# A change to a kernel

A Trainium2 kernel in raw Bass. Each change is traced through the code before it is run; then its result is given, and at the end why.

## The inputs

From the reference program:

~~~python
kernel_name = 'mk_gnn_resnorm_d1_gnn_r8_74b01e'
_drawn_inputs = setup_inputs
def setup_inputs(seed: int=0):
    np.random.seed(seed)
    _w = jnp.asarray
    def _rec_inputs():
        import jax
        import jax.numpy as jnp
        _gk = jax.random.key(seed)
        x = -8.776e-05 + 1 * jax.random.normal(jax.random.fold_in(_gk, 1), (6250, 256), jnp.float32)
        src = jax.random.randint(jax.random.fold_in(_gk, 2), (100000,), 0, 6250, jnp.int32)
        dst = jax.random.randint(jax.random.fold_in(_gk, 3), (100000,), 0, 6250, jnp.int32)
        _o = jnp.argsort(dst, stable=True)
        src = src[_o]
        dst = dst[_o]
        edge_type_16 = jax.random.randint(jax.random.fold_in(_gk, 12), (100000,), 0, 16, jnp.int32)
        edge_weight1 = jax.random.uniform(jax.random.fold_in(_gk, 13), (100000, 1), jnp.float32, 0.0, 0.999998)
        return (x, src, dst, edge_type_16, edge_weight1)
    x, src, dst, edge_type_16, edge_weight1 = _rec_inputs()
    def _L0_gnn_setup():
        import jax, jax.numpy as jnp
        import numpy as np
        N_NODES = 2500
        N_EDGES = 40000
        NUM_RELS = 16
        IN_FEAT = 256
        OUT_FEAT = 256
        key = jax.random.key(seed)
        k_h, k_w, k_n, k_s, k_d, k_r = jax.random.split(key, 6)
        h = jax.random.normal(k_h, (N_NODES, IN_FEAT), dtype=jnp.float32)
        weight = jax.random.normal(k_w, (NUM_RELS, IN_FEAT, OUT_FEAT), dtype=jnp.float32)
        norm = jax.random.uniform(k_n, (N_EDGES, 1), dtype=jnp.float32)
        src = jax.random.randint(k_s, (N_EDGES,), 0, N_NODES, dtype=jnp.int32)
        dst = jax.random.randint(k_d, (N_EDGES,), 0, N_NODES, dtype=jnp.int32)
        rel_type = jax.random.randint(k_r, (N_EDGES,), 0, NUM_RELS, dtype=jnp.int32)
        return {'h': h, 'weight': weight, 'norm': norm, 'src': src, 'dst': dst, 'rel_type': rel_type}
    _L0_gnn_all = _L0_gnn_setup()
    _L0_gnn_in = {k: v for k, v in _L0_gnn_all.items() if k in ('weight',)}
    del _L0_gnn_all
    return {'x': x, 'src': src, 'dst': dst, 'edge_type_16': edge_type_16, 'edge_weight1': edge_weight1, 'L0_gnn_weight': _L0_gnn_in['weight']}
def setup_inputs(seed=0):
    import zlib
    import numpy as np
    out = dict(_drawn_inputs(seed))
    spreads = {}
    factors = {}
    for name, (base, spread) in spreads.items():
        noise = np.random.default_rng([zlib.crc32(name.encode()), seed]).standard_normal(out[name].shape)
        drawn = base * np.exp(spread * noise) if base else spread * noise
        out[name] = jnp.asarray(drawn.astype(out[name].dtype))
    for name, factor in factors.items():
        out[name] = (out[name] * factor).astype(out[name].dtype)
    return out
~~~

## The kernel

This version passes the check below. Parts that the changes do not touch are left out, as marked.

~~~python
import concourse.bass as bass
from concourse import mybir
from contextlib import ExitStack
P = 128
EPS = 1e-5
BLOCK = 14
SEG = (3, 3, 4, 4)
def after(eng, sem, value):
    if not isinstance(value, int) or value > 0:
        eng.wait_ge(sem, value)
def resnorm_gnn(nc, x_cols, weight, src_lanes, rel_lanes, dst_lanes, norm_lanes,
                dst_blocks, out):
    f32, f32r, i32, bf16 = mybir.dt.float32, mybir.dt.float32r, mybir.dt.int32, mybir.dt.bfloat16
    ALU, ACT, AX = mybir.AluOpType, mybir.ActivationFunctionType, mybir.AxisListType
    NODES, F = out.shape
    RELS = 2 * weight.shape[0]
    TILES = x_cols.shape[1] // P
    HALVES = F // P
    PAIRS = RELS // 2
    STAGES = len(SEG)
    STAGE_RELS = RELS // STAGES
    STAGE_PAIRS = PAIRS // STAGES
    STAGE_ROWS = TILES * P * STAGE_RELS
    REL_BITS = STAGE_RELS.bit_length() - 1
    CHUNKS = src_lanes.shape[1]
    BLOCKS = CHUNKS // BLOCK
    SEG_START = [sum(SEG[:s]) for s in range(STAGES + 1)]
    GMAX = max(SEG)
    GROUPS = STAGES * BLOCKS
    RING = 4
# ... lines 31 to 37 stand in the diff
    SORT_BATCHES = BLOCKS // BATCH_BLOCKS
    VCOLS = VALUES * BLOCK
    SLICE = 8
    SCOLS = SLICE * STAGES * BLOCK
    BATCH = 4
    BATCHES = TILES // BATCH
# ... lines 44 to 50 stand in the diff
    first_dram = nc.dram_tensor("first_dram", [BLOCKS, 1], i32).ap()
# ... lines 52 to 68 stand in the diff
            return ctx.enter_context(nc.sbuf_tensor(name, shape, dt))
        def sem(name):
            return ctx.enter_context(nc.semaphore(name))
        w_split = sb("w_split", [P, 2, PAIRS, HALVES, 2 * F], f32r)
        stage = sb("stage", [P, XRING, TROW], f32)
        x_raw = sb("x_raw", [P, XRING, HALVES, P], f32)
        x_split = sb("x_split", [P, XRING, 2, HALVES, P], f32r)
        rows = sb("rows", [P, RING * GMAX, F], f32)
        w_raw = rows[:, :, :].rearrange("p (a s) (h n) -> p a (s h n)", a=4, h=2)
        W_RING = 4
        val = rows[:, :, :].rearrange("p s f -> p (s f)").bitcast(bf16)[:, 0:CHUNKS * VALUES].rearrange(
            "p (b v c) -> p b v c", v=VALUES, c=BLOCK)
        msg = sb("msg", [P, 2, 2, GMAX, F], f32r)
        onehot = sb("onehot", [P, 2, GMAX, P], f32r)
        acc = sb("acc", [P, HALVES, (TILES + 1) * P], f32)
        PAD = RING * GMAX
        row_s = sb("row_s", [P, CHUNKS + PAD], i32)
        norm_s = sb("norm_s", [P, CHUNKS + PAD], f32)
        off_s = sb("off_s", [P, CHUNKS + PAD], f32)
# ... lines 88 to 92 left out
        window_base = sb("window_base", [P, TILES], f32)
        ident = sb("ident", [P, P], f32)
        first_all = sb("first_all", [P, BLOCKS], i32)
        span = sb("span", [BLOCKS, 3], i32)
        further_col = sb("further_col", [BLOCKS, 1], i32)
# ... lines 98 to 116 left out
        def part(k, dt=f32, n=1):
# ... lines 118 to 126 left out
        lane_each = part(2, bf16, 2)[:, 0:P * BLOCK].rearrange("p (n c) -> p n c", c=BLOCK)
        slot_each = part(2, bf16, 2)[:, P * BLOCK:(P + BLOCK) * BLOCK].rearrange("p (s c) -> p s c", c=BLOCK)
        moved = part(4, n=VALUES).rearrange("p (b v c) -> p b v c", v=VALUES, c=BLOCK)
        high_f, packed_i, mlow_i, mdst_f, mnorm_f = part(11), part(12, i32), part(13, i32), part(14), part(15)
        dst_g = flat[0:BLOCKS, 13 * CHUNKS:13 * CHUNKS + BLOCK * P].bitcast(i32)
        hot = lane_hot[:, :, :, :].rearrange("p a n c -> p (a n c)")[:, 0:BLOCKS * STAGES * BLOCK].rearrange(
            "p (b q c) -> p b q c", q=STAGES, c=BLOCK)
# ... lines 134 to 139 left out
        psum = ctx.enter_context(nc.psum_tensor("psum", [P, 8, 2 * F], f32))
        bank = [psum[:, k, :] for k in range(8)]
        SUM_BANKS = 4
        w_in = [sem(f"w_in{k}") for k in range(W_RING)]
        x_in = [sem(f"x_in{b}") for b in range(XRING)]
        stored = [sem(f"stored{b}") for b in range(XRING)]
        gathered = [sem(f"gathered{b}") for b in range(RING * GMAX)]
        w_hi_done, w_lo_done = sem("w_hi_done"), sem("w_lo_done")
        x_hi_done, x_lo_done = sem("x_hi_done"), sem("x_lo_done")
# ... lines 149 to 155 stand in the diff
        placed_done, permuted, moved_done, sorted_done = sem("placed_done"), sem("permuted"), sem("moved_done"), sem("sorted_done")
        row_now_done, norm_now_done, off_now_done = sem("row_now_done"), sem("norm_now_done"), sem("off_now_done")
        pool_passed = sem("pool_passed")
        hi_done, lo_done = sem("hi_done"), sem("lo_done")
        dst_rel_done = sem("dst_rel_done")
        onehot_first, onehot_more = sem("onehot_first"), sem("onehot_more")
        sum_first, sum_more = sem("sum_first"), sem("sum_more")
        all_added, acc_done, turned = sem("all_added"), sem("acc_done"), sem("turned")
        stats_done, aggr_done, std_done, rstd_done = sem("stats_done"), sem("aggr_done"), sem("std_done"), sem("rstd_done")
        shift_done, stats_seen = sem("shift_done"), sem("stats_seen")
        norm_dve, norm_act = sem("norm_dve"), sem("norm_act")
        out_done = [sem("out_done0"), sem("out_done1")]
        block = ctx.enter_context(nc.Block())
        def col(t, i, n=1):
            return t[:, bass.ds(i, n)]
        def chunk(s, beta, j=0):
            return BLOCKS * SEG_START[s] + SEG[s] * beta + j
        def gather_uses(s, u, it, j):
            per_round = ROUND_GROUPS // RING
            return sum(ROUNDS * per_round for n in SEG[:s] if n > j) + per_round * it + u // RING
        @block.sync
# ... lines 177 to 203 stand in the diff
                    sp.wait_ge(w_lo_done, k - W_RING + 1)
# ... lines 205 to 211 stand in the diff
            sp.wait_ge(span_out, 32)
            sp.dma_start(first_all[:, :], first_dram.rearrange("g a -> a g").to_broadcast([P, BLOCKS])).then_inc(ranges_in, 16)
# ... lines 214 to 230 stand in the diff
                sp.dma_start(out[bass.ds(q * BATCH * P, BATCH * P), :].rearrange("(t p) f -> p t f", p=P),
                             out_sb[:, b * BATCH:(b + 1) * BATCH, :]).then_inc(out_done[b], 16)
            with sp.Fori(0, BATCHES // 2) as i:
                store_out(2 * i, 0)
                store_out(2 * i + 1, 1)
            sp.wait_ge(norm_dve, (BATCH // 2) * BATCHES + 1)
            sp.dma_start(out[(TILES - 1) * P:NODES, :], out_sb[0:LAST, 0, :]).then_inc(out_done[0], 16)
            sp.wait_ge(out_done[0], 16 * (BATCHES // 2 + 1))
            sp.wait_ge(out_done[1], 16 * (BATCHES // 2))
        @block.gpsimd
        def _(pool):
# ... lines 242 to 249 left out
            for s in range(STAGES):
                pool.memset(need[:, s:s + 1], float(SEG_START[s + 1] * P if s + 1 < STAGES else 0)).then_inc(consts, 1)
            pool.iota(slot_b[:, :], pattern=[[1, BLOCK]], base=0, channel_multiplier=0,
# ... lines 253 to 257 left out
            pool.iota(window_base[:, :], pattern=[[P, TILES]], base=0, channel_multiplier=0,
                      allow_small_or_imprecise_dtypes=True).then_inc(consts, 1)
            pool.memset(eps[:, :], EPS).then_inc(consts, 1)
            pool.memset(row_s[:, CHUNKS:], 0).then_inc(consts, 1)
            pool.memset(norm_s[:, CHUNKS:], 0.0).then_inc(consts, 1)
            pool.memset(off_s[:, CHUNKS:], 0.0).then_inc(consts, 1)
            def split_rest(m, b):
                pool.wait_ge(x_hi_done, m + 1)
# ... lines 266 to 285 stand in the diff
            def gather(s, it, u, stages):
                beta = ROUND_GROUPS * it + u
                after(pool, lo_done, BLOCKS * s + beta - RING + 1)
                pool.wait_ge(row_now_done, BLOCKS * s + beta + 1)
                pool.sem_inc(pool_passed, 1)
                for j in range(SEG[s]):
                    k = (u % RING) * GMAX + j
                    pool.indirect_dma_start(
                        out=rows[:, k, :], out_offset=None, in_=table[0:stages * STAGE_ROWS, :],
                        in_offset=bass.IndirectOffsetOnAxis(ap=row_now[:, u * GMAX + j:u * GMAX + j + 1], axis=0),
# ... lines 296 to 298 left out
            def segment(s, stages):
                wait_tables(stages - 1)
                if s == 0:
                    for u in range(ROUND_GROUPS):
                        gather(s, 0, u, stages)
                with pool.Fori(1 if s == 0 else 0, ROUNDS) as it:
                    for u in range(ROUND_GROUPS):
# ... lines 306 to 314 left out
        def _(act):
            for dst_t, src_t in ((rel_i, rel_lanes), (src_i, src_lanes), (dst_i, dst_lanes), (norm_f, norm_lanes)):
                act.dma_start(dst_t, src_t[:, :]).then_inc(edges_in, 16)
            act.dma_start(dst_g, dst_blocks[:, :]).then_inc(dst_g_in, 16)
            def split_leading(m, b, used):
                act.wait_ge(x_in[b], 16 * (used + 1))
# ... lines 321 to 345 stand in the diff
                nc.scalar.activation(moved[:, bass.ds(q * BATCH_BLOCKS, BATCH_BLOCKS)].rearrange("p b v c -> p (b v c)"),
                                     bank[SUM_BANKS + b][:, 0:BATCH_BLOCKS * VCOLS], ACT.Copy).then_inc(moved_done, 1)
            with act.Fori(0, 7) as it:
                for half in range(2):
                    transform(1, it, 2 * half)
                    transform(1, it, 2 * half + 1)
                    keep_moved(2 * it + half, half)
            def name_rows(c, r):
                act.copy(row_now[:, r * GMAX:(r + 1) * GMAX], col(row_s, c, GMAX)).then_inc(row_now_done, 1)
                act.copy(norm_now[:, r * GMAX:(r + 1) * GMAX], col(norm_s, c, GMAX)).then_inc(norm_now_done, 1)
                act.copy(off_now[:, r * GMAX:(r + 1) * GMAX], col(off_s, c, GMAX)).then_inc(off_now_done, 1)
            def scale(s, it, u):
                beta = ROUND_GROUPS * it + u
                g = BLOCKS * s + beta
                act.wait_ge(norm_now_done, g + 1)
                act.wait_ge(onehot_first, g + 1)
                for j in range(SEG[s]):
                    k = (u % RING) * GMAX + j
                    act.wait_ge(gathered[k], 16 * (gather_uses(s, u, it, j) + 1))
                    nc.scalar.activation(msg[:, u % 2, 0, j, :], rows[:, k, :], ACT.Copy,
                                         scale=norm_now[:, u * GMAX + j:u * GMAX + j + 1]).then_inc(hi_done, 1)
                if isinstance(beta, int) and beta + RING >= BLOCKS and s + 1 < STAGES:
                    c = chunk(s + 1, beta + RING - BLOCKS)
# ... lines 369 to 397 stand in the diff
                for s in range(STAGES - 1):
                    segment(s, True)
            segment(STAGES - 1, False)
            def normalise(q, b, uses, tiles):
# ... lines 402 to 409 left out
                for t in range(1, BATCH, 2):
                    nc.scalar.activation(out_sb[:, b * BATCH + t, :], bank[b * BATCH + t][:, 0:F], ACT.Identity,
# ... lines 412 to 414 left out
            with act.Fori(1, BATCHES // 2) as i:
# ... lines 416 to 418 left out
        @block.vector
        def _(dve):
            chain = [0]
            def link(instruction):
# ... lines 423 to 430 stand in the diff
                dve.wait_ge(w_hi_done, k + 1)
                nc.vector.tensor_tensor(w_split[:, 1, k].rearrange("p h n -> p (h n)"), w_raw[:, k % W_RING],
                                        w_split[:, 0, k].rearrange("p h n -> p (h n)").bitcast(f32),
                                        ALU.subtract).then_inc(w_lo_done, 1)
            def blocks(t):
                return t.rearrange("p (b c) -> p b c", c=BLOCK)
# ... lines 437 to 440 left out
            link(V.memset(goes_on, 1.0))
            V.memset(goes_on.rearrange("p (b n) -> p b n", n=STAGES * BLOCK)[:, :, 0:1], 0.0)
            link(V.tensor_single_scalar(key_i, rel_i, REL_BITS, ALU.arith_shift_right))
            key_blocks = key_i.rearrange("p (b c) -> p b c", c=BLOCK)
            for q in range(STAGES):
                V.tensor_single_scalar(hot[:, :, q, :], key_blocks, float(q), ALU.is_equal).then_inc(hot_done, 1)
# ... lines 447 to 452 left out
            V.tensor_single_scalar(further_col[:, :], span[:, 2:3], P.bit_length() - 1,
                                   ALU.arith_shift_right).then_inc(span_done, 1)
            link(V.tensor_single_scalar(low_i, rel_i, STAGE_RELS - 1, ALU.bitwise_and))
            link(V.scalar_tensor_tensor(out=srow_i, in0=src_i, scalar=float(STAGE_RELS), in1=low_i,
                                        op0=ALU.mult, op1=ALU.add))
            link(V.scalar_tensor_tensor(out=row_i, in0=key_i, scalar=float(STAGE_ROWS), in1=srow_i,
                                        op0=ALU.mult, op1=ALU.add))
            link(V.tensor_single_scalar(dlow_i, dst_i, P - 1, ALU.bitwise_and))
            link(V.tensor_single_scalar(dhi_i, dst_i, P.bit_length() - 1, ALU.arith_shift_right))
# ... lines 462 to 473 left out
            for i in range(BLOCKS // SLICE):
# ... lines 475 to 482 left out
                link(V.tensor_reduce(pos_f[:, i * SLICE * BLOCK:(i + 1) * SLICE * BLOCK].rearrange("p (b c) -> p b c", c=BLOCK),
                                     ranks.rearrange("p (b q c) -> p b c q", q=STAGES, c=BLOCK), AX.X, ALU.add))
                dve.sem_inc(ranked_done, 1)
            link(V.tensor_reduce(least[:, :], cum[:, :, :].rearrange("p b q -> p q b"), AX.X, ALU.min))
            link(V.tensor_tensor(short[:, :], least[:, :], need[:, :], ALU.is_lt))
            V.tensor_reduce(late[:, :], short[:, :], AX.X, ALU.max).then_inc(late_done, 1)
            link(V.tensor_copy(pos_i, pos_f))
            link(V.tensor_single_scalar(plane_i, pos_i, P - 1, ALU.bitwise_and))
            link(V.tensor_single_scalar(pslot_i, pos_i, P.bit_length() - 1, ALU.arith_shift_right))
            V.tensor_copy(lane_each, lane_b[:, :].rearrange("p (n a) -> p n a", a=1).to_broadcast([P, P, BLOCK]))
            V.tensor_copy(slot_each, slot_b[:, :].rearrange("p (n a) -> p n a", a=1).to_broadcast([P, BLOCK, BLOCK]))
            link(V.tensor_copy(plane_b, plane_i))
            link(V.tensor_copy(pslot_b, pslot_i))
            def place_batch(q):
                after(dve, placed_done, BATCH_BLOCKS * q)
                V.tensor_tensor(slot_hot, col(pslot_b, q * BATCH_BLOCKS * BLOCK, BATCH_BLOCKS * BLOCK).rearrange(
                                    "p (e a c) -> p e a c", a=1, c=BLOCK).to_broadcast([P, BATCH_BLOCKS, BLOCK, BLOCK]),
                                slot_each.rearrange("p (a s) c -> p a s c", a=1).to_broadcast(
                                    [P, BATCH_BLOCKS, BLOCK, BLOCK]),
                                ALU.is_equal).then_inc(slots_done, 1)
                for e in range(BATCH_BLOCKS):
                    n = BATCH_BLOCKS * q + e
                    after(dve, permuted, n - 1)
                    V.tensor_tensor(lane_hot[:, e % 2], col(plane_b, n * BLOCK, BLOCK).rearrange(
                                        "p (a c) -> p a c", a=1).to_broadcast([P, P, BLOCK]),
                                    lane_each, ALU.is_equal).then_inc(lanes_done, 1)
                    dve.wait_ge(slots_done, q + 1)
                    V.tensor_tensor(placed[:, e % 2],
                                    slot_hot[:, e:e + 1].to_broadcast([P, VALUES, BLOCK, BLOCK]),
                                    val[:, bass.ds(n, 1)].rearrange("p b v c -> p (b v) c").rearrange(
                                        "p v (a c) -> p v a c", a=1).to_broadcast([P, VALUES, BLOCK, BLOCK]),
                                    ALU.mult).then_inc(placed_done, 1)
# ... lines 515 to 542 stand in the diff
                V.tensor_tensor(onehot[:, b, 0:n, :],
                                lane[:, :].rearrange("p (a n) -> p a n", a=1).to_broadcast([P, n, P]),
                                offsets.rearrange("p (g a) -> p g a", a=1).to_broadcast([P, n, P]),
                                ALU.is_equal).then_inc(opened, 1)
            def add_window(node, b):
                place = acc[:, :, bass.ds(node, P)]
                V.tensor_tensor(place, place, psum[:, SUM_BANKS + HALVES * b:SUM_BANKS + HALVES * (b + 1), 0:P],
                                ALU.add).then_inc(acc_done, 1)
            def open_group(g, slot, n):
                dve.wait_ge(off_now_done, g + 1)
                lane_is(off_now[:, slot * GMAX:slot * GMAX + n], slot % 2, n, onehot_first)
            def split_group(s, it, u):
                beta = ROUND_GROUPS * it + u
                for j in range(SEG[s]):
                    dve.wait_ge(hi_done, chunk(s, beta, j + 1))
                    k = (u % RING) * GMAX + j
                    split = V.scalar_tensor_tensor(out=msg[:, u % 2, 1, j, :], in0=rows[:, k, :],
                                                   scalar=norm_now[:, u * GMAX + j:u * GMAX + j + 1],
                                                   in1=msg[:, u % 2, 0, j, :].bitcast(f32),
                                                   op0=ALU.mult, op1=ALU.subtract)
                split.then_inc(lo_done, 1)
            def find_group(g):
                node = dve.value_load(first[0:1, bass.ds(g, 1)], min_val=0, max_val=NODES - 1)
                windows = dve.value_load(further[0:1, bass.ds(g, 1)], min_val=0, max_val=TILES - 1)
                return node, windows, dve.snap(more) + g
            def finish_group(g, slot, node, windows, added):
                b = slot % 2
                dve.wait_ge(sum_first, g + 1)
                if not isinstance(g, int) or g > 0:
                    dve.wait_ge(acc_done, added)
                add_window(node, b)
                with dve.If(windows > 0):
                    with dve.Fori(1, windows + 1) as w:
                        V.tensor_scalar(dst_rel[:, :], off_now[:, slot * GMAX:(slot + 1) * GMAX], col(window_base, w),
# ... lines 577 to 584 left out
            def group(s, it, u):
                g = BLOCKS * s + ROUND_GROUPS * it + u
                begins = isinstance(g, int) and g == 0
                if not begins:
                    place = find_group(g - 1)
                split_group(s, it, u)
                if not begins:
                    finish_group(g - 1, (u - 1) % NAMED, *place)
# ... lines 593 to 618 stand in the diff
                for s in range(STAGES - 1):
                    segment(s, True)
            segment(STAGES - 1, False)
            finish_group(GROUPS - 1, NAMED - 1, *find_group(GROUPS - 1))
            dve.wait_ge(acc_done, dve.snap(more) + GROUPS)
            dve.sem_inc(all_added, 1)
            def normalise(q, b, uses, tiles):
                for t in range(tiles):
                    dve.wait_ge(turned, q * BATCH + t + 1)
                    nc.vector.bn_stats(stats[:, b, t, :], bank[b * BATCH + t][:, 0:F]).then_inc(stats_done, 1)
                dve.wait_ge(stats_done, q * BATCH + tiles)
                dve.sem_inc(stats_seen, 1)
# ... lines 631 to 635 left out
                nc.vector.scalar_tensor_tensor(out=shift[:, b, 0:tiles], in0=mean_var[:, b, 0:tiles, 0], scalar=-1.0,
                                               in1=rstd[:, b, 0:tiles], op0=ALU.mult, op1=ALU.mult).then_inc(shift_done, 1)
                if uses is not None:
                    dve.wait_ge(out_done[b], 16 * uses)
                for t in range(0, tiles, 2):
                    nc.vector.tensor_scalar(out_sb[:, b * BATCH + t, :], bank[b * BATCH + t][:, 0:F],
                                            mean_var[:, b, t, 0:1], rstd[:, b, t:t + 1],
                                            ALU.subtract, ALU.mult).then_inc(norm_dve, 1)
            normalise(0, 0, None, BATCH)
            normalise(1, 1, None, BATCH)
            with dve.Fori(1, BATCHES // 2) as i:
                normalise(2 * i, 0, i, BATCH)
                normalise(2 * i + 1, 1, i, BATCH)
# ... lines 649 to 670 stand in the diff
                b = SUM_BANKS + 2 * (i % 2)
                after(pe, ranked_done, i - 1)
                slice_hot = hot[:, i * SLICE:(i + 1) * SLICE].rearrange("p b q c -> p (b q c)")
# ... lines 674 to 682 stand in the diff
                for e in range(BATCH_BLOCKS):
                    pe.wait_ge(placed_done, BATCH_BLOCKS * q + e + 1)
                    for c in range(BLOCK):
                        last = nc.tensor.matmul(bank[SUM_BANKS + b][:, e * VCOLS:(e + 1) * VCOLS],
                                                lane_hot[:, e % 2, :, c],
                                                placed[:, e % 2, :, :, c].rearrange("p v s -> p (v s)"),
                                                start=c == 0, stop=c == BLOCK - 1, skip_group_check=True)
                    last.then_inc(permuted, 1)
            def sort_round(it):
                for half in range(2):
                    permute(2 * it + half, half)
# ... lines 694 to 701 stand in the diff
                for j in range(n):
                    for h in range(HALVES):
                        for a in range(2):
                            last = nc.tensor.matmul(psum[:, SUM_BANKS + HALVES * b + h, 0:P],
# ... lines 706 to 708 left out
                last.then_inc(done, 1)
            def group(s, it, u):
                g = BLOCKS * s + ROUND_GROUPS * it + u
                windows = pe.value_load(further[0:1, bass.ds(g, 1)], min_val=0, max_val=TILES - 1)
                pe.wait_ge(lo_done, g + 1)
                sum_group(u % 2, SEG[s], sum_first)
                with pe.If(windows > 0):
                    with pe.Fori(1, windows + 1):
                        pe.reg_add(more, more, 1)
                        pe.wait_ge(onehot_more, pe.snap(more))
                        sum_group(u % 2, SEG[s], sum_more)
            pe.wait_ge(moved_done, SORT_BATCHES)
            pe.wait_ge(ranges_in, 16 * (1 + 2 * STAGES))
# ... lines 722 to 737 stand in the diff
                for s in range(STAGES - 1):
                    segment(s, True)
            segment(STAGES - 1, False)
            def turn(q, b, tiles, first):
                for t in range(tiles):
                    if not first:
                        pe.wait_ge(norm_act if t % 2 else norm_dve, (BATCH // 2) * (q - 2) + t // 2 + 1)
                    for h in range(HALVES):
                        last = nc.tensor.transpose(bank[b * BATCH + t][:, h * P:(h + 1) * P],
                                                   acc[:, h, bass.ds((q * BATCH + t) * P, P)], ident[:, :])
                    last.then_inc(turned, 1)
# ... lines 749 to 753 left out
def kernel(x, src, dst, edge_type_16, edge_weight1, L0_gnn_weight):
# ... lines 755 to 762 left out
    chunks = -(-edges // (P * BLOCK)) * BLOCK
# ... lines 764 to 787 left out
~~~

## The check

Each version is built for the chip and then run in the instruction-level simulator with its race detector on. The run must end, and the outputs must be finite and agree with the reference within bounds. A version can fail by a data race, a semaphore race, a deadlock, NaN or inf, wrong values, a read of memory that it has not written, or a refusal by the build. The simulator fills memory that was never written with NaN and refuses most reads of bytes that still belong to an earlier tile.

## Change 1, to the kernel above

~~~diff
--- before.py
+++ after.py
@@ -31,7 +31,6 @@
     NAMED = 2 * RING
     ROUNDS = 7
     ROUND_GROUPS = BLOCKS // ROUNDS
-    ROUND_TILES = TILES // ROUNDS
     XRING = 4
     VALUES = 7
     BATCH_BLOCKS = 4
@@ -44,7 +43,7 @@
     TROW = STAGE_RELS * F
     LAST = NODES - (TILES - 1) * P
     CONSTS = 10 + STAGES
-    assert TILES == ROUNDS * ROUND_TILES and BLOCKS == ROUNDS * ROUND_GROUPS == SLICE * ROUNDS
+    assert BLOCKS == ROUNDS * ROUND_GROUPS == SLICE * ROUNDS
     assert ROUND_GROUPS == NAMED
     assert TILES % (2 * BATCH) == 1 and RELS * TILES * P * P < 1 << 24 and SEG_START[-1] == BLOCK
     table = nc.dram_tensor("table", [STAGES * STAGE_ROWS, F], f32).ap()
@@ -52,17 +51,45 @@
     further_dram = nc.dram_tensor("further_dram", [BLOCKS, 1], i32).ap()
     table_tiles = table.rearrange("(t p r) f -> t p (r f)", p=P, r=STAGE_RELS)
     xc = x_cols.rearrange("(h p) n -> p h n", p=P)
-    ROUND_SETS = [(3, 7), (7, 4)] + [(7, 7)] * (STAGES - 1)
-    def slot_uses(length, slot):
-        return len(range(slot, length, XRING))
+    PARTS = [(0, 3, 7), (0, 7, 4), (1, 1, 8),
+             (1, 5, 8), (1, 1, 1), (2, 1, 7),
+             (2, 5, 8), (2, 1, 2), (3, 1, 6),
+             (3, 5, 8), (3, 1, 3)]
+    STEPS = STAGES * TILES
+    assert [sum(n * k for q, n, k in PARTS if q == s) for s in range(STAGES)] == [TILES] * STAGES
+    PARTS.append((STAGES, 1, 1))
+    LEAD = 2
+    LOOP = [3, 6, 9]
+    LAST_ROUND = [[(p, 0, u) for p in parts for u in range(PARTS[p][2])] for parts in ((4, 5), (7, 8), (10,))]
+    def beside_groups(s, it):
+        if not isinstance(it, int) or it < ROUNDS - 2:
+            return [(LOOP[s], it, u) for u in range(PARTS[LOOP[s]][2])]
+        return LAST_ROUND[s] if it == ROUNDS - 2 else []
+    SLOT_START = [0] + [sum(n * k for _, n, k in PARTS[1:p]) % XRING for p in range(1, len(PARTS))]
+    def slot(part, u):
+        return (SLOT_START[part] + u) % XRING
+    def slot_next(part, u):
+        return (u + 1) % PARTS[0][2] % XRING if part == 0 else slot(part, u + 1)
+    def slot_uses(part, b):
+        return len(range((b - SLOT_START[part]) % XRING, PARTS[part][2], XRING))
     def step(part, it, u):
-        length = ROUND_SETS[part][1]
-        before = sum(n * k for n, k in ROUND_SETS[:part])
-        used = sum(n * slot_uses(k, u % XRING) for n, k in ROUND_SETS[:part])
-        return before + length * it + u, used + slot_uses(length, u % XRING) * it + u // XRING
-    STAGE_END_USES = [[sum(n * slot_uses(k, b) for n, k in ROUND_SETS[:s + 2]) for b in range(XRING)]
+        b = slot(part, u)
+        before = sum(n * k for _, n, k in PARTS[:part])
+        used = sum(PARTS[p][1] * slot_uses(p, b) for p in range(part))
+        return before + PARTS[part][2] * it + u, used + slot_uses(part, b) * it + u // XRING
+    def advance(part, it, u, by):
+        u += by
+        while u >= PARTS[part][2]:
+            u -= PARTS[part][2]
+            if not isinstance(it, int) or it + 1 < PARTS[part][1]:
+                it = it + 1
+            elif part + 1 < len(PARTS):
+                part, it = part + 1, 0
+            else:
+                return None
+        return part, it, u
+    STAGE_END_USES = [[sum(n * slot_uses(p, b) for p, (q, n, _) in enumerate(PARTS) if q <= s) for b in range(XRING)]
                       for s in range(STAGES)]
-    STEPS = STAGES * TILES
     ctx = ExitStack()
     with ctx:
         def sb(name, shape, dt):
@@ -149,7 +176,7 @@
         bank_done, evac_done = sem("bank_done"), sem("evac_done")
         edges_in, dst_g_in, acc_in = sem("edges_in"), sem("dst_g_in"), sem("acc_in")
         made, consts, span_done, span_out, ranges_in = sem("made"), sem("consts"), sem("span_done"), sem("span_out"), sem("ranges_in")
-        acc_tail, sort_steps = sem("acc_tail"), sem("sort_steps")
+        sort_steps = sem("sort_steps")
         hot_done, totals_done, late_done = sem("hot_done"), sem("totals_done"), sem("late_done")
         ranked_done = sem("ranked_done")
         slots_done, lanes_done = sem("slots_done"), sem("lanes_done")
@@ -177,27 +204,30 @@
         def _(sp):
             def load_x(part, it, u):
                 m, _ = step(part, it, u)
-                tile = m % TILES if isinstance(m, int) else m - max(part - 1, 0) * TILES
-                sp.dma_start(x_raw[:, u % XRING], xc[:, :, bass.ds(tile * P, P)]).then_inc(x_in[u % XRING], 16)
+                b = slot(part, u)
+                tile = m % TILES if isinstance(m, int) else m - PARTS[part][0] * TILES
+                sp.dma_start(x_raw[:, b], xc[:, :, bass.ds(tile * P, P)]).then_inc(x_in[b], 16)
             def next_use(part, it, u):
-                rounds, length = ROUND_SETS[part]
-                if u + XRING < length:
-                    return part, it, u + XRING
-                if isinstance(it, int) and it + 1 == rounds:
-                    return (part + 1, 0, u % XRING) if part + 1 < len(ROUND_SETS) else None
-                return part, it + 1, u % XRING
-            def run(part, it, s):
-                for u in range(ROUND_SETS[part][1]):
+                distance = XRING
+                if part == 0 and u + XRING >= PARTS[0][2]:
+                    distance = PARTS[0][2] - u + u % XRING
+                return advance(part, it, u, distance)
+            def run(part, it):
+                for u in range(PARTS[part][2]):
                     m, _ = step(part, it, u)
                     after(sp, x_lo_done, m + 1)
                     use = next_use(part, it, u)
                     if use is not None:
                         load_x(*use)
-                    elif u % XRING == 0:
-                        sp.dma_start(x_raw[:, 0], xc[:, :, 0:P]).then_inc(x_in[0], 16)
                     after(sp, evac_done, STAGE_PAIRS * (m + 1))
                     sp.dma_start(table_tiles[bass.ds(m, 1)].rearrange("a p n -> (a p) n"),
-                                 stage[:, u % XRING]).then_inc(stored[u % XRING], 16)
+                                 stage[:, slot(part, u)]).then_inc(stored[slot(part, u)], 16)
+            def run_part(part):
+                rounds = PARTS[part][1]
+                if rounds > 1:
+                    with sp.Fori(0, rounds - 1) as it:
+                        run(part, it)
+                run(part, rounds - 1)
             load_x(0, 0, 0)
             for k in range(PAIRS):
                 if k >= W_RING:
@@ -205,7 +235,7 @@
                 sp.dma_start(w_raw[:, k % W_RING], weight[k]).then_inc(w_in[k % W_RING], 16)
                 if 0 < k < XRING:
                     load_x(0, 0, k)
-            run(0, 0, 0)
+            run(0, 0)
             sp.wait_ge(span_done, 4)
             sp.dma_start(first_dram[:, :], span[:, 0:1]).then_inc(span_out, 16)
             sp.dma_start(further_dram[:, :], further_col[:, :]).then_inc(span_out, 16)
@@ -214,17 +244,13 @@
             for s in range(STAGES):
                 sp.dma_start(first[:, s * BLOCKS:(s + 1) * BLOCKS], first_dram.rearrange("g a -> a g")).then_inc(ranges_in, 16)
                 sp.dma_start(further[:, s * BLOCKS:(s + 1) * BLOCKS], further_dram.rearrange("g a -> a g")).then_inc(ranges_in, 16)
-            run(0, 1, 0)
-            run(0, 2, 0)
-            with sp.Fori(0, 6) as it:
-                run(1, it, 0)
-            run(1, 6, 0)
-            sp.wait_ge(sorted_done, 1)
+            run(0, 1)
+            run(0, 2)
+            run_part(1)
+            sp.wait_ge(sorted_done, 2)
             sp.dma_start(acc[:, :, 0:TILES * P], xc).then_inc(acc_in, 16)
-            for s in range(1, STAGES):
-                with sp.Fori(0, 6) as it:
-                    run(s + 1, it, s)
-                run(s + 1, 6, s)
+            for part in range(LEAD, len(PARTS) - 1):
+                run_part(part)
             def store_out(q, b):
                 sp.wait_ge(norm_dve, (BATCH // 2) * (q + 1))
                 sp.wait_ge(norm_act, (BATCH // 2) * (q + 1))
@@ -266,20 +292,17 @@
                 pool.tensor_tensor(x_split[:, b, 1], x_raw[:, b], x_split[:, b, 0].bitcast(f32),
                                    ALU.subtract).then_inc(x_lo_done, 1)
             split_rest(0, 0)
-            for part, rounds in ((0, 3), (1, 7)):
-                length = ROUND_SETS[part][1]
+            for part in range(LEAD + 1):
                 def run(it):
-                    for u in range(length):
+                    for u in range(PARTS[part][2]):
                         m, _ = step(part, it, u)
-                        split_rest(m + 1, (u + 1) % length % XRING)
-                if part == 0:
-                    for it in range(rounds):
+                        split_rest(m + 1, slot_next(part, u))
+                if part == 1:
+                    with pool.Fori(0, PARTS[1][1]) as it:
                         run(it)
                 else:
-                    with pool.Fori(0, rounds) as it:
+                    for it in range(PARTS[part][1]):
                         run(it)
-            pool.wait_ge(sorted_done, 1)
-            pool.memset(acc[:, :, TILES * P:], 0.0).then_inc(acc_tail, 1)
             def wait_tables(s):
                 for b in range(XRING):
                     pool.wait_ge(stored[b], 16 * STAGE_END_USES[s][b])
@@ -321,25 +344,27 @@
                 after(act, bank_done, STAGE_PAIRS * (m - 2))
                 nc.scalar.activation(x_split[:, b, 0], x_raw[:, b], ACT.Copy).then_inc(x_hi_done, 1)
             def transform(part, it, u):
-                length = ROUND_SETS[part][1]
                 m, used = step(part, it, u)
-                if u + 1 < length:
+                if PARTS[part][1] == 1 and u + 1 == PARTS[part][2]:
+                    m_next, used_next = step(part + 1, 0, 0)
+                elif u + 1 < PARTS[part][2]:
                     m_next, used_next = step(part, it, u + 1)
                 else:
                     m_next, used_next = step(part, it + 1, 0)
-                split_leading(m_next, (u + 1) % length % XRING, used_next)
-                after(act, stored[u % XRING], 16 * used)
+                split_leading(m_next, slot_next(part, u), used_next)
+                b = slot(part, u)
+                after(act, stored[b], 16 * used)
                 for k in range(STAGE_PAIRS):
                     act.wait_ge(bank_done, STAGE_PAIRS * m + k + 1)
-                    nc.scalar.activation(stage[:, u % XRING, k * 2 * F:(k + 1) * 2 * F],
-                                         bank[(u % 2) * STAGE_PAIRS + k], ACT.Copy).then_inc(evac_done, 1)
+                    nc.scalar.activation(stage[:, b, k * 2 * F:(k + 1) * 2 * F],
+                                         bank[(b % 2) * STAGE_PAIRS + k], ACT.Copy).then_inc(evac_done, 1)
             split_leading(0, 0, 0)
             for k in range(PAIRS):
                 act.wait_ge(w_in[k % W_RING], 16 * (k // W_RING + 1))
                 nc.scalar.activation(w_split[:, 0, k].rearrange("p h n -> p (h n)"), w_raw[:, k % W_RING],
                                      ACT.Copy).then_inc(w_hi_done, 1)
-            for it in range(3):
-                for u in range(ROUND_TILES):
+            for it in range(PARTS[0][1]):
+                for u in range(PARTS[0][2]):
                     transform(0, it, u)
             def keep_moved(q, b):
                 act.wait_ge(permuted, BATCH_BLOCKS * (q + 1))
@@ -369,29 +394,36 @@
                 else:
                     c = chunk(s, beta + RING)
                 name_rows(c, (u + RING) % NAMED)
-            act.wait_ge(sorted_done, 1)
-            for g in range(RING):
-                name_rows(chunk(0, g), g)
+            for u in range(PARTS[LEAD][2]):
+                if u == 6:
+                    act.wait_ge(sorted_done, 1)
+                    for g in range(RING):
+                        name_rows(chunk(0, g), g)
+                transform(LEAD, 0, u)
             act.wait_ge(late_done, 1)
             is_late = act.value_load(late[0:1, 0:1], min_val=0, max_val=1)
             def segment(s, beside):
                 def run(it):
+                    steps = beside_groups(s, it) if beside else []
                     for u in range(ROUND_GROUPS):
                         scale(s, it, u)
-                        if beside and u < ROUND_TILES:
-                            transform(s + 2, it, u)
+                        if u < len(steps):
+                            transform(*steps[u])
                 if s == 0:
                     run(0)
-                apart = SEG[s] != SEG[min(s + 1, STAGES - 1)]
-                with act.Fori(1 if s == 0 else 0, ROUNDS - apart) as it:
+                with act.Fori(1 if s == 0 else 0, ROUNDS - 2) as it:
                     run(it)
-                if apart:
-                    run(ROUNDS - 1)
+                run(ROUNDS - 2)
+                run(ROUNDS - 1)
             with act.If(is_late > 0):
-                for s in range(1, STAGES):
-                    with act.Fori(0, ROUNDS) as it:
-                        for u in range(ROUND_TILES):
-                            transform(s + 1, it, u)
+                for part in range(LEAD + 1, len(PARTS) - 1):
+                    if PARTS[part][1] > 1:
+                        with act.Fori(0, PARTS[part][1]) as it:
+                            for u in range(PARTS[part][2]):
+                                transform(part, it, u)
+                    else:
+                        for u in range(PARTS[part][2]):
+                            transform(part, 0, u)
                 for s in range(STAGES - 1):
                     segment(s, False)
             with act.If(is_late < 1):
@@ -423,8 +455,10 @@
                 chain[0] += 1
                 instruction.then_inc(sort_steps, 1)
                 dve.wait_ge(sort_steps, chain[0])
-            def split_rest(m, b):
-                dve.wait_ge(x_hi_done, m + 1)
+            def next_rest(part, it, u):
+                m, _ = step(part, it, u)
+                b = slot_next(part, u)
+                dve.wait_ge(x_hi_done, m + 2)
                 nc.vector.tensor_tensor(x_split[:, b, 1], x_raw[:, b], x_split[:, b, 0].bitcast(f32),
                                         ALU.subtract).then_inc(x_lo_done, 1)
             for k in range(PAIRS):
@@ -515,28 +549,33 @@
             place_batch(0)
             with dve.Fori(1, SORT_BATCHES) as q:
                 place_batch(q)
-            def by_segment(s, t):
-                return t.rearrange("p (b c) -> p b c", c=BLOCK)[:, :, SEG_START[s]:SEG_START[s + 1]]
-            def summing(s, t):
-                return t[:, BLOCKS * SEG_START[s]:BLOCKS * SEG_START[s + 1]].rearrange("p (b c) -> p b c", c=SEG[s])
             dve.wait_ge(moved_done, SORT_BATCHES)
-            link(V.scalar_tensor_tensor(out=blocks(high_f), in0=moved[:, :, 2, :], scalar=256.0, in1=moved[:, :, 1, :],
-                                        op0=ALU.mult, op1=ALU.add))
-            link(V.scalar_tensor_tensor(out=blocks(packed_i), in0=blocks(high_f), scalar=256.0, in1=moved[:, :, 0, :],
-                                        op0=ALU.mult, op1=ALU.add))
-            link(V.tensor_single_scalar(mlow_i, packed_i, P - 1, ALU.bitwise_and))
-            link(V.scalar_tensor_tensor(out=blocks(mdst_f), in0=moved[:, :, 3, :], scalar=float(P), in1=blocks(mlow_i),
-                                        op0=ALU.mult, op1=ALU.add))
-            link(V.tensor_tensor(blocks(mnorm_f), moved[:, :, 4, :], moved[:, :, 5, :], ALU.add))
             dve.wait_ge(ranges_in, 16 * (1 + 2 * STAGES))
-            for s in range(STAGES):
-                V.tensor_single_scalar(summing(s, row_s), by_segment(s, packed_i), P.bit_length() - 1, ALU.arith_shift_right)
-                V.tensor_tensor(summing(s, norm_s), by_segment(s, mnorm_f),
-                                moved[:, :, 6, SEG_START[s]:SEG_START[s + 1]], ALU.add)
-                link(V.tensor_tensor(summing(s, off_s), by_segment(s, mdst_f),
+            def unpack(s):
+                def seg(t):
+                    return t.rearrange("p (b c) -> p b c", c=BLOCK)[:, :, SEG_START[s]:SEG_START[s + 1]]
+                def summing(t):
+                    return t[:, BLOCKS * SEG_START[s]:BLOCKS * SEG_START[s + 1]].rearrange("p (b c) -> p b c", c=SEG[s])
+                part_of = [moved[:, :, v, SEG_START[s]:SEG_START[s + 1]] for v in range(VALUES)]
+                V.tensor_tensor(seg(mnorm_f), part_of[4], part_of[5], ALU.add)
+                link(V.scalar_tensor_tensor(out=seg(high_f), in0=part_of[2], scalar=256.0, in1=part_of[1],
+                                            op0=ALU.mult, op1=ALU.add))
+                V.tensor_tensor(summing(norm_s), seg(mnorm_f), part_of[6], ALU.add)
+                link(V.scalar_tensor_tensor(out=seg(packed_i), in0=seg(high_f), scalar=256.0, in1=part_of[0],
+                                            op0=ALU.mult, op1=ALU.add))
+                V.tensor_single_scalar(summing(row_s), seg(packed_i), P.bit_length() - 1, ALU.arith_shift_right)
+                link(V.tensor_single_scalar(seg(mlow_i), seg(packed_i), P - 1, ALU.bitwise_and))
+                link(V.scalar_tensor_tensor(out=seg(mdst_f), in0=part_of[3], scalar=float(P), in1=seg(mlow_i),
+                                            op0=ALU.mult, op1=ALU.add))
+                link(V.tensor_tensor(summing(off_s), seg(mdst_f),
                                      first_all[:, :].rearrange("p (g a) -> p g a", a=1).to_broadcast([P, BLOCKS, SEG[s]]),
                                      ALU.subtract))
+            unpack(0)
             dve.sem_inc(sorted_done, 1)
+            for s in range(1, STAGES):
+                unpack(s)
+            dve.sem_inc(sorted_done, 1)
+            link(V.memset(acc[:, :, TILES * P:], 0.0))
             more = dve.alloc_register("dve_more")
             dve.reg_mov(more, 0)
             def lane_is(offsets, b, n, opened):
@@ -593,26 +632,31 @@
                 n = max(SEG[s], SEG[min(s + 1, STAGES - 1)]) if u == ROUND_GROUPS - 1 else SEG[s]
                 open_group(g + 1, (u + 1) % NAMED, n)
             dve.wait_ge(acc_in, 16)
-            dve.wait_ge(acc_tail, 1)
+            dve.wait_ge(x_lo_done, step(LEAD + 1, 0, 0)[0] + 1)
             is_late = dve.value_load(late[0:1, 0:1], min_val=0, max_val=1)
             open_group(0, 0, SEG[0])
             def segment(s, beside):
                 def run(it):
+                    steps = beside_groups(s, it) if beside else []
                     for u in range(ROUND_GROUPS):
                         group(s, it, u)
-                        if beside and u < ROUND_TILES:
-                            m, _ = step(s + 2, it, u)
-                            split_rest(m + 1, (u + 1) % ROUND_TILES % XRING)
+                        if u < len(steps):
+                            next_rest(*steps[u])
                 if s == 0:
                     run(0)
-                with dve.Fori(1 if s == 0 else 0, ROUNDS) as it:
+                with dve.Fori(1 if s == 0 else 0, ROUNDS - 2) as it:
                     run(it)
+                run(ROUNDS - 2)
+                run(ROUNDS - 1)
             with dve.If(is_late > 0):
-                for s in range(1, STAGES):
-                    with dve.Fori(0, ROUNDS) as it:
-                        for u in range(ROUND_TILES):
-                            m, _ = step(s + 1, it, u)
-                            split_rest(m + 1, (u + 1) % ROUND_TILES % XRING)
+                for part in range(LEAD + 1, len(PARTS) - 1):
+                    if PARTS[part][1] > 1:
+                        with dve.Fori(0, PARTS[part][1]) as it:
+                            for u in range(PARTS[part][2]):
+                                next_rest(part, it, u)
+                    else:
+                        for u in range(PARTS[part][2]):
+                            next_rest(part, 0, u)
                 for s in range(STAGES - 1):
                     segment(s, False)
             with dve.If(is_late < 1):
@@ -649,22 +693,23 @@
             normalise(BATCHES, 0, BATCHES // 2, 1)
         @block.tensor
         def _(pe):
-            PARTS = ((0, 0), (0, 1), (1, 0))
+            PRODUCTS = ((0, 0), (0, 1), (1, 0))
             def transform(part, it, u):
-                s = max(part - 1, 0)
+                s, b = PARTS[part][0], slot(part, u)
                 m, _ = step(part, it, u)
                 pe.wait_ge(x_lo_done, m + 1)
+                back = 1 if u == 0 and part <= 1 and isinstance(it, int) else 2
                 for k in range(STAGE_PAIRS):
                     pair = STAGE_PAIRS * s + k
                     if part == 0 and it == 0 or (u == 0 and k == 0):
                         pe.wait_ge(w_lo_done, pair + 1)
-                    after(pe, evac_done, STAGE_PAIRS * (m - (1 if u == 0 else 2)) + k + 1)
-                    steps = [(a, c, h) for a, c in PARTS for h in range(HALVES)]
+                    after(pe, evac_done, STAGE_PAIRS * (m - back) + k + 1)
+                    steps = [(a, c, h) for a, c in PRODUCTS for h in range(HALVES)]
                     for n, (a, c, h) in enumerate(steps):
-                        last = nc.tensor.matmul(bank[(u % 2) * STAGE_PAIRS + k], x_split[:, u % XRING, a, h],
+                        last = nc.tensor.matmul(bank[(b % 2) * STAGE_PAIRS + k], x_split[:, b, a, h],
                                                 w_split[:, c, pair, h], start=n == 0, stop=n == len(steps) - 1)
                     last.then_inc(bank_done, 1)
-            for u in range(ROUND_TILES):
+            for u in range(PARTS[0][2]):
                 transform(0, 0, u)
             pe.wait_ge(hot_done, STAGES)
             for i in range(BLOCKS // SLICE):
@@ -674,9 +719,9 @@
                 nc.tensor.matmul(bank[b][:, 0:SCOLS], ones_b[:, :], slice_hot, start=True, stop=True)
                 nc.tensor.matmul(bank[b + 1][:, 0:SCOLS], later_b[:, :], slice_hot,
                                  start=True, stop=True).then_inc(totals_done, 1)
-                if i < ROUND_TILES:
+                if i < PARTS[0][2]:
                     transform(0, 1, i)
-            for u in range(ROUND_TILES):
+            for u in range(PARTS[0][2]):
                 transform(0, 2, u)
             def permute(q, b):
                 after(pe, moved_done, q - 1)
@@ -694,8 +739,10 @@
                     transform(1, it, 2 * half)
                     transform(1, it, 2 * half + 1)
             sort_round(0)
-            with pe.Fori(1, 7) as it:
+            with pe.Fori(1, PARTS[1][1]) as it:
                 sort_round(it)
+            for u in range(PARTS[LEAD][2]):
+                transform(LEAD, 0, u)
             more = pe.alloc_register("pe_more")
             pe.reg_mov(more, 0)
             def sum_group(b, n, done):
@@ -722,16 +769,25 @@
             pe.wait_ge(late_done, 1)
             is_late = pe.value_load(late[0:1, 0:1], min_val=0, max_val=1)
             def segment(s, beside):
-                with pe.Fori(0, ROUNDS) as it:
+                def run(it):
+                    steps = beside_groups(s, it) if beside else []
                     for u in range(ROUND_GROUPS):
-                        if beside and u < ROUND_TILES:
-                            transform(s + 2, it, u)
+                        if u < len(steps):
+                            transform(*steps[u])
                         group(s, it, u)
+                with pe.Fori(0, ROUNDS - 2) as it:
+                    run(it)
+                run(ROUNDS - 2)
+                run(ROUNDS - 1)
             with pe.If(is_late > 0):
-                for s in range(1, STAGES):
-                    with pe.Fori(0, ROUNDS) as it:
-                        for u in range(ROUND_TILES):
-                            transform(s + 1, it, u)
+                for part in range(LEAD + 1, len(PARTS) - 1):
+                    if PARTS[part][1] > 1:
+                        with pe.Fori(0, PARTS[part][1]) as it:
+                            for u in range(PARTS[part][2]):
+                                transform(part, it, u)
+                    else:
+                        for u in range(PARTS[part][2]):
+                            transform(part, 0, u)
                 for s in range(STAGES - 1):
                     segment(s, False)
             with pe.If(is_late < 1):
~~~

### Trace

1. Hunks in order.
   - Constants: ROUND_TILES and ROUND_SETS go; PARTS, LEAD, LOOP, LAST_ROUND, SLOT_START, `slot`, `slot_next`, `advance` and a new `step` arrive.
   - Semaphore `acc_tail` goes.
   - SP: `load_x`, `next_use` and `run` use the new slots; the `acc` DMA now waits `sorted_done` 2.
   - Pool: splits through part 2; its memset of the acc tail goes.
   - ACT: `transform` uses `slot`; part 2 runs before the segments, with the first `name_rows` at u == 6; rounds 5 and 6 are peeled.
   - DVE: `unpack(s)` per segment, two `sorted_done` increments, the tail memset, a wait on `x_lo_done`, and `next_rest`.
   - PE: banks by `b % 2`, a new `back`, part 2 ahead of the sums, peeled rounds.

2. Tables. TILES = 49, BLOCKS = 56, CHUNKS = 784. Tiles per stage are 21+28, 8+40+1, 7+40+2 and 6+40+3, each 49. SLOT_START = 0,0,0,0,0,1,0,0,2,0,0,3. Part 0 gives slots 0,1,2,3,0,1,2 per round, and from step 21 on the slot is (m-21) % 4. Junctions: `slot_next(0,6)` = 0, `slot_next(4,0)` = 1 = start of part 5, `slot_next(5,6)` = 0, `slot_next(7,1)` = 2, `slot_next(8,5)` = 0, `slot_next(10,2)` = 3 = start of the sentinel. `used` sums the uses of that same slot. `STAGE_END_USES[0]` = 13,13,13,10, total 49; the sentinel has stage 4 and is never counted.

3. Does each SP load go to the slot just released?
   - Part 0: u=3 takes distance 7 and lands on u=3 of the next round. u=4,5,6 take distance 3 and land on 0,1,2.
   - Part 3, last round: u=4 gives (4,0,0), u=5 gives (5,0,0) in slot 1, u=7 gives (5,0,2) in slot 3.
   - Part 4: gives (5,0,3), slot 0.
   - Part 9, last: u=7 gives (11,0,0), m=196, slot 3, tile 0.
   - Part 10: every u returns None.
   - Symbolic trip in part 3: m = 57+8it+u, tile m-49, starting at 8.

   The load waits `x_lo_done` m+1, so the old x_raw reads are over. One load per slot is in flight, because the load waits `x_lo_done` m+1, and one store, because ACT waits `stored[b]` at 16*used; the DMA counts cannot mix.

4. PSUM banks. Part 0 u=6 (slot 2) and the next u=0 (slot 0) share banks 0 and 1. `back` is 1 there, and also at part 1 with int it=0 (m=21 after m=20). Part 1 inside its Fori has a symbolic `it`, so back = 2; four steps per round alternate parity, and the previous owner is m-2. Parts 2 and up continue the alternation: m=98 has slot 1, m=97 slot 0. The wait `STAGE_PAIRS * (m - back) + k + 1` covers exactly that evacuation. At m=8, back 2 names m=6, later than the true owner 5, so it is merely stricter.

5. x_split reuse: `split_leading` waits bank_done 2*(m-2), which covers the owner m-3 in part 0 and m-4 later. The lower half follows x_hi_done.

6. Two engines increment `x_lo_done`. Pool does m=0, then 1..57 (part 2 ends at m=56, plus one), 58 increments. DVE's first `next_rest(3,0,0)` is m=58. Could a DVE increment meet a wait meant for Pool? `dve.wait_ge(x_lo_done, step(LEAD + 1, 0, 0)[0] + 1)` waits 58 before either branch, so it cannot.

7. Does the advance work deadlock before the segments? SP stops after step 48 until `sorted_done` 2, having loaded x for 49..52. ACT therefore stalls in transform m=52, needing x of 53. DVE meanwhile needs `moved_done` 14, already given by ACT's loop, and `ranges_in`, issued by SP before run(0,1). It needs nothing of part 2, so it reaches 2, SP loads acc and resumes. DVE then waits acc_in and x_lo_done 58, fed by SP, ACT, PE and Pool, none of which waits for DVE's groups. ACT's u == 6 wait needs only the first increment.

8. Early naming against later unpacking. `name_rows` for g=0..3 reads columns 3g..3g+3, at most 12, all below 168 and written by `unpack(0)`. DVE writes 168 upward afterwards. Group 55 reads 165..168, but that copy comes in scale(51), behind `onehot_first`, which DVE raises after all unpacking. Disjoint first, ordered later.

9. `unpack` itself. mnorm has no link of its own, yet the link on high_f follows it on the strict FIFO Vector queue before norm_s reads it. The Trainium skill's VectorE page warns of stale same-engine reads with no semaphore; here a semaphore and an intervening operation stand between. packed_i waits for high_f, row_s and mlow for packed_i, mdst for mlow, off_s for mdst. Shapes are [P,56,SEG] on both sides. Values stay under 2^24 by the assert. The last link precedes each `sem_inc`.

10. Acc reuse. Scratch parts lie in `flat`, whose definition is left out; taking it as acc, the SP DMA comes after increment 2, so every unpack read is finished. The tail memset touches columns 6272..6399 of each half, the DMA 0..6271, so they are disjoint. Its `link` completes before `add_window`. Each wait on `acc_tail` in the printed lines went with it.

11. w_split: stage 1 waits w_lo_done 3 only for pair 2, while pair 3 is also read. PE has by then waited `hot_done` and the `placed_done` counts, raised by Vector instructions queued after all eight splits. The strict FIFO order covers pair 3, and part 2 still stands behind the sort rounds.

12. Segments. ACT and DVE for s=0 run int 0, then Fori 1..4, then 5 and 6; PE runs Fori 0..4, then 5, 6. All take part 3 for rounds 0..4, LAST_ROUND in 5 (1+7, 2+6, 3 steps), nothing in 6. Is there a cycle at group u? PE transform m needs x_lo m+1 from DVE after group u-1. ACT needs bank_done of m, issued by PE before group u. DVE `next_rest` needs x_hi m+2, from ACT's transform m after scale u, which needs only onehot, gathers and ACT's own earlier `norm_now_done`. All point backwards. Round 6 peeled: beta = 48+u, and u>=4 names chunk(s+1, u-4), the same columns as the continuing formula where SEG is equal.

13. Tables in use: segment 1 needs stage 1, ended by m=97 in round 5; stores of m>=98 go to rows of stage 2 or 3, outside what a gather of two stages may read. How Pool's branch passes `stages` is left out.

14. Names: `slot` as a parameter in `open_group` and `finish_group` shadows the function, which neither calls. PE's old PARTS became PRODUCTS, so the global is intact. PE's int `bass.ds(g, 1)` has the form DVE already uses.

15. Last transform: m=195 splits 196 into slot 3. ACT waits x_in[3] for the load issued at part 9 u=7, and DVE's final `next_rest` follows. Nothing is left unfed.

16. Weighing: no fault was found. The riskiest new access is the reading of row_s, norm_s and off_s while later segments are still unpacked, closed by chunk(0,3)+4 = 13 < 168 and `onehot_first`. Next is the handover of `x_lo_done`, closed by the wait for 58. What remains is unprinted code, such as a leftover use of a removed name. The forecast is a pass.

Verdict before the run: it passes the check (chance of passing: 86 in 100).

### Result

The version passed the check.

## Why change 1 passed

A near version failed with a semaphore race:

~~~text
SemaphoreRace: DVE (I-14405) increments semaphore 131:x_lo_done from 58 to 59 and is not ordered after SP (I-35722)'s wait for it >= 58, which can be met by Pool (I-1097) (incremented it to 58) and also by this update: on hardware the wait may pass after either.
~~~

From that version to this one:

~~~diff
--- before.py
+++ after.py
@@ -633,4 +633,5 @@
                 open_group(g + 1, (u + 1) % NAMED, n)
             dve.wait_ge(acc_in, 16)
+            dve.wait_ge(x_lo_done, step(LEAD + 1, 0, 0)[0] + 1)
             is_late = dve.value_load(late[0:1, 0:1], min_val=0, max_val=1)
             open_group(0, 0, SEG[0])
~~~

`x_lo_done` is raised by two engines. Pool's `split_rest` covers steps 0 to 57, because `range(LEAD + 1)` ends at step 56 and splits one ahead: 58 increments. DVE's `next_rest` takes over with step 58, the increment from 58 to 59.

DVE's own wait there is `dve.wait_ge(x_hi_done, m + 2)`, 59 for m = 57. ACT reaches that leading split after evacuating step 56, which proves step 56's matmuls ran and so `x_lo_done` at 57. It does not prove Pool's split of step 57. Nothing else in the printed lines orders Pool's last increment before DVE's first.

The added `dve.wait_ge(x_lo_done, step(LEAD + 1, 0, 0)[0] + 1)` is a wait for 58, ahead of both branches on `is_late`. DVE can therefore increment only after all of Pool's.

The near version lacks only that line, and its message names exactly this pair: DVE raising 58 to 59 against SP's wait for 58, which Pool (I-1097) was to meet. The SP wait is likely `after(sp, x_lo_done, m + 1)` at m = 57. If DVE's increment stood in for Pool's, SP could reload `x_raw` while Pool still reads it (not run). The deciding rule, that a wait must not be one that either of two increments can meet when these are unordered with each other and with the wait, comes from the message.

On a chip. No chip run of this version is shown, and a pass in the simulator leaves that open.

The trace in hindsight. The forecast was right. Step 6 decided it: it counts Pool's 58 increments and quotes the wait for 58 that precedes both branches. It names neither SP as the waiter nor why `x_hi_done` fails to order the engines, and step 16 ranks this handover only second.

Step 5 is false in "the owner m-3 in part 0": with seven steps a round the previous owner is m-3, m-4 or, for slot 3, m-7. Its "m-4 later" fails too at the start of part 1: steps 21 to 23 follow owners m-3 and step 24 follows m-7. The wait covers all of these.

Step 10 took `flat` to be `acc` and step 13 left `stages` open, both on left-out lines. The pass settles for the simulator that no race, deadlock or wrong value follows there on the paths that ran, nor from a leftover removed name.

To carry over. When a change moves the point at which one engine takes over another's increments of a shared semaphore, count the first engine's last value and check that the second's first increment is ordered after it, or after each wait that this increment could otherwise meet.
